# Deeper kv ring, later halve and reduce slots, and the residual expert weights moved from GpSimd to VectorE

A Trainium2 kernel in raw Bass, reviewed for correctness before it was run.

## The reference

~~~python
import numpy as np
import jax
import jax.numpy as jnp
def _softmax(x, axis=-1):
    return jax.nn.softmax(x, axis=axis)
def _gelu(x):
    return jax.nn.gelu(x, approximate=True)
def _silu(x):
    return jax.nn.silu(x)
def _sigmoid(x):
    return jax.nn.sigmoid(x)
def _layernorm(x, axis=-1, eps=1e-05):
    m = jnp.mean(x, axis=axis, keepdims=True)
    v = jnp.var(x, axis=axis, keepdims=True)
    return (x - m) / jnp.sqrt(v + eps)
def _scatter_add(tgt, idx, src, axis=0):
    return tgt.at[idx].add(src)
def _segment_sum(src, seg, n):
    return jax.ops.segment_sum(src, seg, n)
kernel_name = 'mk_flamingo_gated_d1_seqx_r8_472787'
def setup_inputs(seed: int=0):
    np.random.seed(seed)
    _w = jnp.asarray
    def _rec_inputs():
        import jax
        import jax.numpy as jnp
        _rk = jax.random.key(seed)
        x = -0.0002928 + 1 * jax.random.normal(jax.random.fold_in(_rk, 1), (16, 128, 256), jnp.float32)
        _lenS = 128 - jax.random.randint(jax.random.fold_in(_rk, 7), (16,), 0, max(1, 128 // 4) + 1, jnp.int32)
        _lenS2 = 128 - jax.random.randint(jax.random.fold_in(_rk, 8), (16,), 0, max(1, 128 // 4) + 1, jnp.int32)
        fside_S2_0 = -0.00337071 + 1.01897 * jax.random.normal(jax.random.fold_in(_rk, 11), (128,), jnp.float32)
        _ctx_2048P = jax.random.normal(jax.random.fold_in(_rk, 12), (16, 16, 256), jnp.float32)
        _ctx_2048c = jax.random.dirichlet(jax.random.fold_in(_rk, 512), 0.3 * jnp.ones((16,), jnp.float32), (16, 128))
        _ctx_2048t = jnp.einsum('bsk,bkd->bsd', _ctx_2048c, _ctx_2048P)
        _ctx_2048t = _ctx_2048t * jax.lax.rsqrt(jnp.mean(jnp.square(_ctx_2048t)) + 1e-12) * 0.953939
        ctx_2048 = 0.000675642 + 1.00031 * (_ctx_2048t + 0.3 * jax.random.normal(jax.random.fold_in(_rk, 612), (16, 128, 256), jnp.float32))
        _g = jax.random.normal(jax.random.fold_in(_rk, 9001), (2, 1), jnp.float32)
        _g = jnp.sign(_g) * jnp.maximum(jnp.abs(_g), 1.0) + (_g == 0) * 1.0
        g_xattn = _g[0]
        g_ffn = _g[1]
        return (x, fside_S2_0, ctx_2048, g_xattn, g_ffn)
    x, fside_S2_0, ctx_2048, g_xattn, g_ffn = _rec_inputs()
    def _L0_xattn_setup():
        import jax, jax.numpy as jnp
        import numpy as np
        key = jax.random.key(seed)
        ks = jax.random.split(key, 5)
        B, D, L, NH = (2, 128, 256, 8)
        H = D // NH
        return {'v': jax.random.normal(ks[0], (B, D, L), jnp.float32), 'k': jax.random.normal(ks[1], (H, L), jnp.float32) * 0.1, 'bias': jax.random.normal(ks[2], (D,), jnp.float32), 'x1': jax.random.normal(ks[3], (B, D, L), jnp.float32), 'x2': jax.random.normal(ks[4], (B, D, L), jnp.float32), 'num_heads': NH}
    _L0_xattn_all = _L0_xattn_setup()
    _L0_xattn_in = {k: v for k, v in _L0_xattn_all.items() if k in ('k',)}
    del _L0_xattn_all
    def _L0_ffn_setup():
        import jax, jax.numpy as jnp
        import numpy as np
        K_TOP = 2
        key = jax.random.key(seed)
        k0, k1, k2 = jax.random.split(key, 3)
        B, S, D, E, F = (4, 256, 256, 8, 256)
        x = jax.random.normal(k0, (B, S, D), dtype=jnp.float32)
        Wr = jax.random.normal(k1, (D, E), dtype=jnp.float32) * 0.02
        We = jax.random.normal(k2, (E, D, F), dtype=jnp.float32) * 0.02
        be = jnp.zeros((E, F), dtype=jnp.float32)
        return {'x': x, 'Wr': Wr, 'We': We, 'be': be}
    _L0_ffn_all = _L0_ffn_setup()
    _L0_ffn_in = {k: v for k, v in _L0_ffn_all.items() if k in ('Wr', 'We', 'be')}
    del _L0_ffn_all
    return {'x': x, 'fside_S2_0': fside_S2_0, 'ctx_2048': ctx_2048, 'g_xattn': g_xattn, 'g_ffn': g_ffn, 'L0_xattn_k': _L0_xattn_in['k'], 'L0_ffn_Wr': _L0_ffn_in['Wr'], 'L0_ffn_We': _L0_ffn_in['We'], 'L0_ffn_be': _L0_ffn_in['be']}
def reference(x, fside_S2_0, ctx_2048, g_xattn, g_ffn, L0_xattn_k, L0_ffn_Wr, L0_ffn_We, L0_ffn_be):
    import jax
    import jax.numpy as jnp
    def _L0_xattn_ref(v, k, bias, x1, x2, num_heads):
        import jax, jax.numpy as jnp
        import numpy as np
        B, D, L = v.shape
        H = D // num_heads
        fft_size = 2 * L
        vr = v.reshape(B, H, num_heads, L)
        x1r = x1.reshape(B, H, num_heads, L)
        x2r = x2.reshape(B, H, num_heads, L)
        kv = vr[:, :, :, None, :] * x2r[:, :, None, :, :]
        k_f = jnp.fft.rfft(k.astype(jnp.float32), n=fft_size)
        y = jnp.fft.irfft(jnp.fft.rfft(kv, n=fft_size) * k_f[None, :, None, None, :], n=fft_size)[..., :L]
        skip = bias.astype(jnp.float32).reshape(H, num_heads)[None, :, :, None, None]
        y = y + kv * skip
        out = jnp.einsum('bhijl,bhil->bhjl', y, x1r)
        return out.reshape(B, D, L)
    def _L0_ffn_ref(x, Wr, We, be):
        import jax, jax.numpy as jnp
        import numpy as np
        K_TOP = 2
        logits = jnp.einsum('bsd,de->bse', x, Wr)
        w, sel = jax.lax.top_k(logits, K_TOP)
        w = jax.nn.softmax(w, axis=-1)
        E = We.shape[0]
        gate = jnp.einsum('bsk,bske->bse', w, jax.nn.one_hot(sel, E, dtype=w.dtype))
        out = jnp.zeros(x.shape[:2] + (We.shape[2],), dtype=x.dtype)
        for e in range(E):
            out = out + gate[..., e:e + 1] * (jnp.einsum('bsd,df->bsf', x, We[e]) + be[e])
        return out
    x = x + jnp.tanh(g_xattn[0]) * _L0_xattn_ref(_layernorm(x, axis=-1), L0_xattn_k, fside_S2_0, ctx_2048, ctx_2048, 8)
    x = x + jnp.tanh(g_ffn[0]) * _L0_ffn_ref(_layernorm(x, axis=-1), L0_ffn_Wr, L0_ffn_We, L0_ffn_be)
    return x
_drawn_inputs = setup_inputs
def setup_inputs(seed=0):
    import zlib
    import numpy as np
    out = dict(_drawn_inputs(seed))
    spreads = {'L0_ffn_be': (0.0, 0.459)}
    factors = {}
    for name, (base, spread) in spreads.items():
        noise = np.random.default_rng([zlib.crc32(name.encode()), seed]).standard_normal(out[name].shape)
        drawn = base * np.exp(spread * noise) if base else spread * noise
        out[name] = jnp.asarray(drawn.astype(out[name].dtype))
    for name, factor in factors.items():
        out[name] = (out[name] * factor).astype(out[name].dtype)
    return out
~~~

## The kernel before

This version passed the check below.

~~~python
import concourse.bass as bass
from concourse import mybir
from concourse.alu_op_type import AluOpType as ALU
from contextlib import ExitStack
F32 = mybir.dt.float32
F32R = mybir.dt.float32r
U32 = mybir.dt.uint32
ACT = mybir.ActivationFunctionType
P = 128
B, S, L = 16, 128, 256
H = 16
J = S // H
E, F = 8, 256
TOP = 2
EPS = 1e-5
BG = 4
G = B // BG
LB = L // P
PAIR = J * J
HALF = 2
BH = BG // HALF
QUADS = 4
QH = H // QUADS
UNITS = BG * E // 2
KPAD = P + L
LAG = 17
SLOTS = H + LAG + G * UNITS
WCH = 8
WCW = LB * E * F // WCH
def due(slot, at, later=0):
    g, h = divmod(slot - later, H)
    return (g + at[1],) if h == at[0] and 0 <= g + at[1] < G else ()
def unit_at(slot):
    k = slot - H - LAG
    return (divmod(k, UNITS),) if 0 <= k < G * UNITS else ()
AT_STATS, AT_ROOT, AT_SCALES, AT_NORM = (0, 1), (4, 1), (6, 1), (6, 1)
AT_PRODUCTS, AT_V, AT_C, AT_SKIP, AT_TERM, AT_XT = (9, 1), (9, 1), (11, 1), (13, 1), (13, 1), (6, 0)
AT_LAST_HALVE, AT_LAST_REDUCE = (0, -1), (1, -1)
AT_MIX, AT_RESIDUAL, AT_ROOT1, AT_NORM1 = (4, -1), (4, -1), (5, -1), (7, -1)
AT_XN, AT_ROUND, AT_REST = (9, -1), (9, -1), (9, -1)
AT_ROUTE, AT_TOP, AT_GATES = (12, -1), (12, -1), (13, -1)
AT_GATES_T, AT_BIAS0, AT_START0, AT_BIAS1, AT_START1 = (15, -1), (0, -2), (1, -2), (2, -2), (2, -2)
def due(slot, at, later=0):
    g, h = divmod(slot - later, H)
    return (g + at[1],) if h == at[0] and 0 <= g + at[1] < G else ()
def unit_at(slot):
    k = slot - H - LAG
    return (divmod(k, UNITS),) if 0 <= k < G * UNITS else ()
V, C, SKIP, MIX, XN = "v", "ctx", "skip", "mix", "xn"
TURNS = [(V, 0), (C, 0), (SKIP, 0)]
for _slot in range(SLOTS):
    for _kind, _at in ((MIX, AT_MIX), (XN, AT_XN), (V, AT_V), (C, AT_C), (SKIP, AT_SKIP)):
        TURNS += [(_kind, _g) for _g in due(_slot, _at)]
def turn_count(kind, g, c):
    return HALF * TURNS.index((kind, g)) + c + 1
def build(nc, x, bias, ctx_in, g_xattn, g_ffn, toep_in, wr, we, be, out):
    es = ExitStack()
    with es:
        def sb(name, shape, dt=F32):
            return es.enter_context(nc.sbuf_tensor(name, shape, dt))
        def sem(name):
            return es.enter_context(nc.semaphore(name))
        def bank(name, shape):
            return es.enter_context(nc.psum_tensor(name, shape, F32))
        ident = sb("ident", [P, P])
        head_ones = sb("head_ones", [P, P])
        toep = sb("toep", [P, H, L])
        we_f = sb("we_f", [P, LB, E, F])
        we_hi = sb("we_hi", [P, LB, E, F], F32R)
        we_lo = sb("we_lo", [P, LB, E, F], F32R)
        wr_f = sb("wr_f", [P, LB, E])
        wr_hi = sb("wr_hi", [P, LB, E], F32R)
        wr_lo = sb("wr_lo", [P, LB, E], F32R)
        be_sb = sb("be_sb", [E, F])
        bias_sb = sb("bias_sb", [P, 1])
        bias_g = sb("bias_g", [P, 1])
        g_raw = sb("g_raw", [P, 2])
        g_tanh = sb("g_tanh", [P, 2])
        g_half = sb("g_half", [P, 2])
        eps = sb("eps", [P, 1])
        iota_e = sb("iota_e", [P, E])
        x_sb = sb("x_sb", [P, B * L])
        stats = sb("stats", [P, B, 6])
        mv = sb("mv", [P, B, 2])
        sd = sb("sd", [P, B])
        rstd = sb("rstd", [P, B])
        shift = sb("shift", [P, B])
        ctx_sb = sb("ctx_sb", [P, BG, L])
        v_sb = sb("v_sb", [P, BG, L])
        w_sb = sb("w_sb", [P, BG, L])
        t_sb = sb("t_sb", [P, BG, L])
        xt_sb = sb("xt_sb", [P, BG, L])
        vT = sb("vT", [P, 2, LB, BG, S])
        cT = sb("cT", [P, 2, LB, BG, S])
        kv = sb("kv", [P, 4, LB * BG, J, J])
        z_sb = sb("z_sb", [P, 2, QH, LB * BG, J, J])
        z4 = sb("z4", [P, 2, QH, LB * BG, J // 2, J])
        z2 = sb("z2", [P, QH, LB * BG, J // 4, J])
        mixT = sb("mixT", [P, LB * BG, H, J])
        x1 = sb("x1", [P, BG, L])
        stats1 = sb("stats1", [P, BG, 6])
        mv1 = sb("mv1", [P, BG, 2])
        sd1 = sb("sd1", [P, BG])
        rstd1 = sb("rstd1", [P, BG])
        xn = sb("xn", [P, BG, L])
        xnT_hi = sb("xnT_hi", [P, 2, BG, LB, S], F32R)
        xnT_lo = sb("xnT_lo", [P, 2, BG, LB, S], F32R)
        logits = sb("logits", [P, BG, E])
        top8 = sb("top8", [P, BG, 8])
        idx8 = sb("idx8", [P, BG, 8], U32)
        idxf = sb("idxf", [P, BG, TOP])
        diff = sb("diff", [P, BG])
        tdiff = sb("tdiff", [P, BG])
        wts = sb("wts", [P, BG, TOP])
        gk = sb("gk", [P, TOP, BG, E])
        gate = sb("gate", [P, 2, BG, E])
        gateT = sb("gateT", [E, BG, S])
        acc = sb("acc", [P, 2, BG, F])
        Y = [bank(f"Y{n}", [P, LB * BG, PAIR]) for n in range(3)]
        M = [bank(f"M{n}", [P, 2, F]) for n in range(2)]
        T = [bank(f"T{n}", [P, 4, P]) for n in range(2)]
        R = bank("R", [P, 512])
        x_in, ctx_s = [sem(f"x_loaded{g}") for g in range(G)], sem("ctx_loaded")
        toep_s = [sem(f"toep_loaded{q}") for q in range(QUADS)]
        we_in, small_in, g_in = sem("we_loaded"), sem("small_loaded"), sem("gains_loaded")
        ident0, ident_s = sem("ident_zeroed"), sem("ident_ready")
        ones0, ones1, ones_s = sem("ones_filled"), sem("ones_cut"), sem("head_ones_ready")
        iota_s, eps_s, tanh_s, gains_s = sem("iota_ready"), sem("eps_ready"), sem("tanh_ready"), sem("gains_ready")
        we_hi_s, we_lo_s = sem("we_hi_ready"), sem("we_lo_ready")
        wr_hi_s, wr_lo_s = sem("wr_hi_ready"), sem("wr_lo_ready")
        stats_s, mv_s, sd_s = sem("stats_ready"), sem("mean_var_ready"), sem("sd_ready")
        rstd_s, shift_s = sem("rstd_ready"), sem("shift_ready")
        v_s, w_s, t_s, xt_s = sem("v_ready"), sem("w_ready"), sem("bias_term_ready"), sem("xt_ready")
        turn_s = sem("turn_ready")
        vcT_s = sem("vT_cT_ready")
        kv_s, y_s, z_s = sem("kv_ready"), sem("y_ready"), sem("z_ready")
        z4_s, z2_s, mixT_s = sem("z4_ready"), sem("z2_ready"), sem("mixT_ready")
        x1_s, stats1_s, mv1_s = sem("x1_ready"), sem("stats1_ready"), sem("mean_var1_ready")
        sd1_s, rstd1_s, xn_s = sem("sd1_ready"), sem("rstd1_ready"), sem("xn_ready")
        xhi_s, xlo_s = sem("xnT_hi_ready"), sem("xnT_lo_ready")
        logit_s, lcopy_s, top_s, idx_s = sem("logits_ready"), sem("logits_copied"), sem("top_ready"), sem("index_ready")
        idxf_s, diff_s, tdiff_s, wts_s = sem("idxf_ready"), sem("diff_ready"), sem("tdiff_ready"), sem("weights_ready")
        gk_s, gate_s = sem("gate_parts_ready"), sem("gate_ready")
        gT_s, gTc_s, zb_s = sem("gateT_in_psum"), sem("gateT_ready"), sem("expert_bias_ready")
        start_s, acc_s, add_s = sem("acc_started"), sem("acc_half_added"), sem("unit_added")
        m_s = sem("unit_ready")
        out_s = [[sem(f"out_stored{n}_{b}") for b in range(BG)] for n in range(2)]
        def after(eng, s, n):
            if n > 0:
                eng.wait_ge(s, n)
        def half(t, c):
            return t[:, BH * c:BH * (c + 1)].rearrange("p b l -> p (b l)")
        def piece(t, n):
            return t[:].rearrange("p n e f -> p (n e f)")[:, WCW * n:WCW * (n + 1)]
        block = es.enter_context(nc.Block())
        @block.sync
        def _(sp):
            def load_x(g):
                sp.dma_start(x_sb[:, g * BG * L:(g + 1) * BG * L].rearrange("p (b l) -> p b l", l=L),
                             x[g * BG:(g + 1) * BG].rearrange("b s l -> s b l")).then_inc(x_in[g], 16)
            def load_ctx(g):
                after(sp, t_s, HALF * g)
                sp.dma_start(ctx_sb[:], ctx_in[g * BG:(g + 1) * BG].rearrange("b s l -> s b l")).then_inc(ctx_s, 16)
            def load_toep(q):
                sp.dma_start(toep[:, QH * q:QH * (q + 1), :], toep_in[:, QH * q:QH * (q + 1), :]).then_inc(toep_s[q], 16)
            load_x(0)
            load_ctx(0)
            load_toep(0)
            load_toep(1)
            load_x(1)
            load_toep(2)
            load_toep(3)
            for n in range(LB):
                sp.dma_start(we_f[:, n], we[:, P * n:P * (n + 1)].rearrange("e p f -> p e f")).then_inc(we_in, 16)
            for g in range(2, G):
                load_x(g)
            load_ctx(1)
            for slot in range(SLOTS):
                for g in due(slot, AT_TERM, 2):
                    if g + 1 < G:
                        load_ctx(g + 1)
                for g, u in unit_at(slot):
                    if u % (UNITS // BG) == UNITS // BG - 1:
                        b = u // (UNITS // BG)
                        sp.wait_ge(add_s, UNITS * g + u + 1)
                        sp.dma_start(out[g * BG + b], acc[:, g % 2, b, :]).then_inc(out_s[g % 2][b], 16)
            for g in (G - 2, G - 1):
                for b in range(BG):
                    sp.wait_ge(out_s[g % 2][b], 16 * (g // 2 + 1))
        @block.gpsimd
        def _(pool):
            pool.memset(ident[:], 0.0).then_inc(ident0, 1)
            pool.wait_ge(ident0, 1)
            pool.affine_select(out=ident[:], in_=ident[:], compare_op=ALU.not_equal, fill=1.0, base=0,
                               pattern=[[-1, P]], channel_multiplier=1).then_inc(ident_s, 1)
            pool.memset(head_ones[:], 1.0).then_inc(ones0, 1)
            pool.wait_ge(ones0, 1)
            pool.affine_select(out=head_ones[:], in_=head_ones[:], compare_op=ALU.is_ge, fill=0.0, base=0,
                               pattern=[[-J, H], [0, J]], channel_multiplier=1).then_inc(ones1, 1)
            pool.wait_ge(ones1, 1)
            pool.affine_select(out=head_ones[:], in_=head_ones[:], compare_op=ALU.is_ge, fill=0.0, base=J - 1,
                               pattern=[[J, H], [0, J]], channel_multiplier=-1).then_inc(ones_s, 1)
            pool.iota(iota_e[:], [[1, E]], base=0, channel_multiplier=0,
                      allow_small_or_imprecise_dtypes=True).then_inc(iota_s, 1)
            def pairs(g, h):
                if h == 0:
                    pool.wait_ge(vcT_s, 4 * g + 4)
                after(pool, y_s, H * g + h - 3)
                s = slice(J * h, J * (h + 1))
                vi = vT[:, g % 2, :, :, s].rearrange("p n b i -> p (n b) i").unsqueeze(3).broadcast_to([P, LB * BG, J, J])
                cj = cT[:, g % 2, :, :, s].rearrange("p n b i -> p (n b) i").unsqueeze(2).broadcast_to([P, LB * BG, J, J])
                pool.tensor_tensor(kv[:, h % 4], vi, cj, ALU.mult).then_inc(kv_s, 1)
            def halve(g, q):
                pool.wait_ge(z_s, H * g + QH * (q + 1))
                after(pool, z2_s, QUADS * g + q - 1)
                z = z_sb[:, q % 2].rearrange("p h n i j -> p (h n) (i j)")
                o = z4[:, q % 2].rearrange("p h n i j -> p (h n) (i j)")
                pool.tensor_tensor(o, z[:, :, 0:PAIR // 2], z[:, :, PAIR // 2:], ALU.add).then_inc(z4_s, 1)
            def add_bias_term(g, c):
                pool.wait_ge(t_s, HALF * g + c + 1)
                after(pool, x1_s, HALF * g)
                pool.tensor_tensor(half(xt_sb, c), x_sb[:, (g * BG + BH * c) * L:(g * BG + BH * (c + 1)) * L],
                                   half(t_sb, c), ALU.add).then_inc(xt_s, 1)
            for slot in range(G * H + 1):
                g, h = divmod(slot, H)
                if g < G:
                    pairs(g, h)
                for q in range(QUADS):
                    for p in due(slot, (QH * (q + 1) + 1, 0) if q < QUADS - 1 else AT_LAST_HALVE):
                        halve(p, q)
                for c in range(HALF):
                    for p in due(slot, AT_XT, c):
                        add_bias_term(p, c)
                if 1 <= slot <= WCH:
                    n = slot - 1
                    pool.wait_ge(we_hi_s, n + 1)
                    pool.tensor_tensor(piece(we_lo, n), piece(we_f, n), piece(we_hi, n), ALU.subtract).then_inc(we_lo_s, 1)
        @block.scalar
        def _(act):
            act.dma_start(g_raw[:, 0:1], g_xattn.partition_broadcast(P)).then_inc(g_in, 16)
            act.dma_start(g_raw[:, 1:2], g_ffn.partition_broadcast(P)).then_inc(g_in, 16)
            act.dma_start(bias_sb[:], bias.rearrange("(s o) -> s o", o=1)).then_inc(g_in, 16)
            act.dma_start(wr_f[:], wr.rearrange("(n p) e -> p n e", p=P)).then_inc(small_in, 16)
            act.dma_start(be_sb[:], be).then_inc(small_in, 16)
            act.wait_ge(g_in, 48)
            act.activation(g_tanh[:], g_raw[:], ACT.Tanh).then_inc(tanh_s, 1)
            def root(g):
                o = slice(BG * g, BG * (g + 1))
                act.wait_ge(eps_s, 1)
                act.wait_ge(mv_s, BG * (g + 1))
                act.activation(sd[:, o], mv[:, o, 1], ACT.Sqrt, bias=eps[:]).then_inc(sd_s, 1)
            def normalise(g):
                act.wait_ge(shift_s, g + 1)
                if g > 0:
                    act.wait_ge(turn_s, turn_count(V, g - 1, 1))
                    act.wait_ge(w_s, HALF * g)
                for b in range(BG):
                    n = g * BG + b
                    act.activation(v_sb[:, b], x_sb[:, n * L:(n + 1) * L], ACT.Identity,
                                   bias=shift[:, n:n + 1], scale=rstd[:, n:n + 1]).then_inc(v_s, 1)
            def keep(kind, dst, g, c):
                act.wait_ge(turn_s, turn_count(kind, g, c))
                after(act, kv_s, H * (g - 1))
                after(act, z_s, H * (g - 1))
                act.activation(dst[:, g % 2, :, BH * c:BH * (c + 1), :],
                               T[c][:].rearrange("p (n b) s -> p n b s", n=LB), ACT.Copy).then_inc(vcT_s, 1)
            def root1(g, c):
                o = slice(BH * c, BH * (c + 1))
                act.wait_ge(mv1_s, BG * g + BH * (c + 1))
                after(act, rstd1_s, HALF * g)
                act.activation(sd1[:, o], mv1[:, o, 1], ACT.Sqrt, bias=eps[:]).then_inc(sd1_s, 1)
            def round_xn(g, c):
                act.wait_ge(turn_s, turn_count(XN, g, c))
                after(act, m_s, UNITS * (g - 1))
                act.activation(xnT_hi[:, g % 2, BH * c:BH * (c + 1)].rearrange("p b n s -> p (b n) s"), T[c][:],
                               ACT.Copy).then_inc(xhi_s, 1)
            def logistic(g):
                act.wait_ge(diff_s, g + 1)
                act.activation(tdiff[:], diff[:], ACT.Tanh, scale=0.5).then_inc(tdiff_s, 1)
            def keep_gates(g):
                act.wait_ge(gT_s, g + 1)
                after(act, zb_s, HALF * g)
                act.activation(gateT[:], R[0:E, :].rearrange("e (b s) -> e b s", b=BG), ACT.Copy).then_inc(gTc_s, 1)
            root(0)
            normalise(0)
            for kind, dst in ((V, vT), (C, cT)):
                for c in range(HALF):
                    keep(kind, dst, 0, c)
            for slot in range(SLOTS):
                for g in due(slot, AT_ROOT1):
                    root1(g, 0)
                    root1(g, 1)
                for g in due(slot, AT_ROOT):
                    root(g)
                for g in due(slot, AT_NORM):
                    normalise(g)
                for g in due(slot, AT_ROUND):
                    round_xn(g, 0)
                    round_xn(g, 1)
                for g in due(slot, AT_TOP):
                    logistic(g)
                for g in due(slot, AT_V):
                    keep(V, vT, g, 0)
                    keep(V, vT, g, 1)
                for g in due(slot, AT_C):
                    keep(C, cT, g, 0)
                    keep(C, cT, g, 1)
                for g in due(slot, AT_GATES_T):
                    keep_gates(g)
                if slot == 0:
                    act.wait_ge(we_in, 16 * LB)
                    for n in range(WCH):
                        act.activation(piece(we_hi, n), piece(we_f, n), ACT.Copy).then_inc(we_hi_s, 1)
                    act.wait_ge(small_in, 32)
                    act.activation(wr_hi[:], wr_f[:], ACT.Copy).then_inc(wr_hi_s, 1)
        @block.tensor
        def _(pe):
            pe.wait_ge(ident_s, 1)
            def claim(kind, g, c):
                n = TURNS.index((kind, g)) - 1
                if n >= 0:
                    before, p = TURNS[n]
                    if before == V:
                        pe.wait_ge(vcT_s, 4 * p + c + 1)
                    elif before == C:
                        pe.wait_ge(vcT_s, 4 * p + HALF + c + 1)
                    elif before == SKIP:
                        pe.wait_ge(t_s, HALF * p + c + 1)
                    elif before == MIX:
                        pe.wait_ge(x1_s, HALF * p + c + 1)
                    else:
                        pe.wait_ge(xlo_s, HALF * p + c + 1)
            def turn4(c, blocks):
                for n, block_ in enumerate(blocks):
                    last = pe.transpose(T[c][:, n, :], block_, ident[:])
                last.then_inc(turn_s, 1)
            def transpose_v(g, c):
                pe.wait_ge(v_s, BG * g + BH * (c + 1))
                claim(V, g, c)
                turn4(c, [v_sb[:, b, P * n:P * (n + 1)] for n in range(LB) for b in range(BH * c, BH * (c + 1))])
            def transpose_c(g, c):
                pe.wait_ge(ctx_s, 16 * (g + 1))
                claim(C, g, c)
                turn4(c, [ctx_sb[:, b, P * n:P * (n + 1)] for n in range(LB) for b in range(BH * c, BH * (c + 1))])
            def sum_heads(g, c):
                if g == 0:
                    pe.wait_ge(ones_s, 1)
                pe.wait_ge(w_s, HALF * g + c + 1)
                claim(SKIP, g, c)
                pe.matmul(T[c][:].rearrange("p n s -> p (n s)"), head_ones[:], half(w_sb, c),
                          start=True, stop=True).then_inc(turn_s, 1)
            def conv(g, h):
                if g == 0 and h % QH == 0:
                    pe.wait_ge(toep_s[h // QH], 16)
                pe.wait_ge(kv_s, H * g + h + 1)
                after(pe, z_s, H * g + h - 2)
                y = Y[(H * g + h) % 3][:].rearrange("p n q -> p (n q)")
                m = kv[:, h % 4].rearrange("p n i j -> p (n i j)")
                lower = BG * PAIR
                pe.matmul(y, toep[:, h, 0:P], m, start=True, stop=False)
                pe.matmul(y[:, lower:], toep[:, h, P:L], m[:, 0:lower], start=False, stop=True).then_inc(y_s, 1)
            def unit(g, u):
                b, e = u // (E // 2), 2 * (u % (E // 2))
                if g == 0 and u == 0:
                    pe.wait_ge(we_lo_s, WCH)
                after(pe, add_s, UNITS * g + u - 1)
                o = M[u % 2][:]
                for n in range(LB):
                    pe.matmul(o, xnT_hi[:, g % 2, b, n], we_hi[:, n, e:e + 2], start=(n == 0), stop=False)
                    pe.matmul(o, xnT_hi[:, g % 2, b, n], we_lo[:, n, e:e + 2], start=False, stop=False)
                    last = pe.matmul(o, xnT_lo[:, g % 2, b, n], we_hi[:, n, e:e + 2], start=False, stop=(n == LB - 1))
                last.then_inc(m_s, 1)
            def transpose_mix(g, c):
                pe.wait_ge(mixT_s, QUADS * (g + 1))
                claim(MIX, g, c)
                turn4(c, [mixT[:, n * BG + b].rearrange("p h j -> p (h j)")
                                     for b in range(BH * c, BH * (c + 1)) for n in range(LB)])
            def transpose_xn(g, c):
                pe.wait_ge(xn_s, BG * g + BH * (c + 1))
                claim(XN, g, c)
                turn4(c, [xn[:, b, P * n:P * (n + 1)] for b in range(BH * c, BH * (c + 1)) for n in range(LB)])
            def route(g):
                if g == 0:
                    pe.wait_ge(wr_lo_s, 1)
                pe.wait_ge(xlo_s, HALF * (g + 1))
                after(pe, start_s, HALF * g)
                for b in range(BG):
                    terms = [(x_, w_, n) for n in range(LB) for x_ in (xnT_hi, xnT_lo) for w_ in (wr_hi, wr_lo)]
                    for t, (x_, w_, n) in enumerate(terms):
                        last = pe.matmul(R[:, E * b:E * (b + 1)], x_[:, g % 2, b, n], w_[:, n], start=(t == 0), stop=(t == len(terms) - 1))
                last.then_inc(logit_s, 1)
            def transpose_gates(g):
                pe.wait_ge(gate_s, g + 1)
                for b in range(BG):
                    last = pe.matmul(R[0:E, S * b:S * (b + 1)], gate[:, g % 2, b], ident[:], start=True, stop=True)
                last.then_inc(gT_s, 1)
            def expert_bias(g, c):
                if g == 0:
                    pe.wait_ge(small_in, 32)
                pe.wait_ge(gTc_s, g + 1)
                after(pe, start_s, HALF * g + c)
                for b in range(BH):
                    last = pe.matmul(R[:, F * b:F * (b + 1)], gateT[:, BH * c + b], be_sb[:], start=True, stop=True)
                last.then_inc(zb_s, 1)
            for turn in (transpose_v, transpose_c, sum_heads):
                for c in range(HALF):
                    turn(0, c)
            for slot in range(SLOTS):
                g, h = divmod(slot, H)
                if g < G:
                    conv(g, h)
                for at, turn in ((AT_MIX, transpose_mix), (AT_XN, transpose_xn), (AT_V, transpose_v), (AT_C, transpose_c),
                                 (AT_SKIP, sum_heads)):
                    for p in due(slot, at):
                        turn(p, 0)
                        turn(p, 1)
                for p in due(slot, AT_ROUTE):
                    route(p)
                for p in due(slot, AT_GATES_T):
                    transpose_gates(p)
                for p in due(slot, AT_BIAS0):
                    expert_bias(p, 0)
                for p in due(slot, AT_BIAS1):
                    expert_bias(p, 1)
                for p, u in unit_at(slot):
                    unit(p, u)
        @block.vector
        def _(dve):
            dve.memset(eps[:], EPS).then_inc(eps_s, 1)
            def row_stats(b):
                dve.bn_stats(stats[:, b], x_sb[:, L * b:L * (b + 1)]).then_inc(stats_s, 1)
                dve.wait_ge(stats_s, b + 1)
                dve.bn_aggr(mv[:, b], stats[:, b]).then_inc(mv_s, 1)
            def scales(g):
                o = slice(BG * g, BG * (g + 1))
                dve.wait_ge(sd_s, g + 1)
                dve.reciprocal(rstd[:, o], sd[:, o]).then_inc(rstd_s, 1)
                dve.wait_ge(rstd_s, g + 1)
                dve.scalar_tensor_tensor(out=shift[:, o], in0=mv[:, o, 0], scalar=-1.0, in1=rstd[:, o],
                                         op0=ALU.mult, op1=ALU.mult).then_inc(shift_s, 1)
            def products(g, c):
                dve.wait_ge(ctx_s, 16 * (g + 1))
                dve.wait_ge(v_s, BG * g + BH * (c + 1))
                if g > 0:
                    dve.wait_ge(turn_s, turn_count(SKIP, g - 1, c))
                dve.scalar_tensor_tensor(out=half(w_sb, c), in0=half(v_sb, c), scalar=bias_g[:], in1=half(ctx_sb, c),
                                         op0=ALU.mult, op1=ALU.mult).then_inc(w_s, 1)
            def bias_term(g, c):
                dve.wait_ge(turn_s, turn_count(SKIP, g, c))
                after(dve, xt_s, HALF * (g - 1) + c + 1)
                dve.tensor_tensor(half(t_sb, c), T[c][:].rearrange("p n s -> p (n s)"),
                                  half(ctx_sb, c), ALU.mult).then_inc(t_s, 1)
            def weigh(g, h):
                dve.wait_ge(y_s, H * g + h + 1)
                q = h // QH
                if h % QH == 0:
                    after(dve, z4_s, QUADS * g + q - 1)
                ci = cT[:, g % 2, :, :, J * h:J * (h + 1)].rearrange("p n b i -> p (n b) i").unsqueeze(3)
                dve.tensor_tensor(z_sb[:, q % 2, h % QH], Y[(H * g + h) % 3][:].rearrange("p n (i j) -> p n i j", i=J),
                                  ci.broadcast_to([P, LB * BG, J, J]), ALU.mult).then_inc(z_s, 1)
            def reduce(g, q):
                dve.wait_ge(z4_s, QUADS * g + q + 1)
                after(dve, mixT_s, QUADS * g + q)
                z = z4[:, q % 2].rearrange("p h n i j -> p (h n) (i j)")
                dve.tensor_tensor(z2[:].rearrange("p h n i j -> p (h n) (i j)"), z[:, :, 0:2 * J], z[:, :, 2 * J:],
                                  ALU.add).then_inc(z2_s, 1)
                dve.wait_ge(z2_s, QUADS * g + q + 1)
                if q == 0 and g > 0:
                    dve.wait_ge(turn_s, turn_count(MIX, g - 1, 1))
                a, b = (z2[:, :, :, i].rearrange("p h n j -> p n h j") for i in range(2))
                dve.tensor_tensor(mixT[:, :, QH * q:QH * (q + 1)], a, b, ALU.add).then_inc(mixT_s, 1)
            def residual(g, c):
                dve.wait_ge(turn_s, turn_count(MIX, g, c))
                dve.wait_ge(xt_s, HALF * g + c + 1)
                after(dve, start_s, HALF * g)
                dve.scalar_tensor_tensor(out=half(x1, c), in0=T[c][:].rearrange("p n s -> p (n s)"),
                                         scalar=g_tanh[:, 0:1], in1=half(xt_sb, c), op0=ALU.mult, op1=ALU.add).then_inc(x1_s, 1)
            def row_stats1(g, c):
                dve.wait_ge(x1_s, HALF * g + c + 1)
                for b in range(BH * c, BH * (c + 1)):
                    dve.bn_stats(stats1[:, b], x1[:, b]).then_inc(stats1_s, 1)
                for b in range(BH * c, BH * (c + 1)):
                    dve.wait_ge(stats1_s, BG * g + b + 1)
                    dve.bn_aggr(mv1[:, b], stats1[:, b]).then_inc(mv1_s, 1)
            def normalise1(g, c):
                o = slice(BH * c, BH * (c + 1))
                dve.wait_ge(sd1_s, HALF * g + c + 1)
                dve.reciprocal(rstd1[:, o], sd1[:, o]).then_inc(rstd1_s, 1)
                dve.wait_ge(rstd1_s, HALF * g + c + 1)
                if g > 0:
                    dve.wait_ge(turn_s, turn_count(XN, g - 1, c))
                for b in range(BH * c, BH * (c + 1)):
                    dve.tensor_scalar(xn[:, b], x1[:, b], mv1[:, b, 0:1], rstd1[:, b:b + 1],
                                      ALU.subtract, ALU.mult).then_inc(xn_s, 1)
            def rest_xn(g, c):
                dve.wait_ge(xhi_s, HALF * g + c + 1)
                o = slice(BH * c, BH * (c + 1))
                dve.tensor_tensor(xnT_lo[:, g % 2, o].rearrange("p b n s -> p (b n) s"), T[c][:],
                                  xnT_hi[:, g % 2, o].rearrange("p b n s -> p (b n) s"), ALU.subtract).then_inc(xlo_s, 1)
            def top_two(g):
                dve.wait_ge(logit_s, g + 1)
                dve.tensor_copy(logits[:], R[:, 0:BG * E].rearrange("p (b e) -> p b e", b=BG)).then_inc(lcopy_s, 1)
                dve.wait_ge(lcopy_s, g + 1)
                for b in range(BG):
                    dve.max(top8[:, b], logits[:, b]).then_inc(top_s, 1)
                for b in range(BG):
                    dve.wait_ge(top_s, BG * g + b + 1)
                    dve.max_index(idx8[:, b], top8[:, b], logits[:, b]).then_inc(idx_s, 1)
                dve.tensor_tensor(diff[:], top8[:, :, 0], top8[:, :, 1], ALU.subtract).then_inc(diff_s, 1)
                dve.wait_ge(idx_s, BG * (g + 1))
                dve.tensor_copy(idxf[:], idx8[:, :, 0:TOP]).then_inc(idxf_s, 1)
            def gates(g):
                dve.wait_ge(tdiff_s, g + 1)
                for k in range(TOP):
                    dve.tensor_scalar(wts[:, :, k], tdiff[:], g_half[:, k:k + 1], g_half[:, 0:1], ALU.mult, ALU.add).then_inc(wts_s, 1)
                dve.wait_ge(idxf_s, g + 1)
                dve.wait_ge(wts_s, TOP * (g + 1))
                for b in range(BG):
                    for k in range(TOP):
                        dve.tensor_scalar(gk[:, k, b], iota_e[:], idxf[:, b, k:k + 1], wts[:, b, k:k + 1],
                                          ALU.is_equal, ALU.mult).then_inc(gk_s, 1)
                dve.wait_ge(gk_s, BG * TOP * (g + 1))
                after(dve, add_s, UNITS * (g - 1))
                dve.tensor_tensor(gate[:, g % 2], gk[:, 0], gk[:, 1], ALU.add).then_inc(gate_s, 1)
            def start(g, c):
                dve.wait_ge(zb_s, HALF * g + c + 1)
                for b in range(BH * c, BH * (c + 1)):
                    after(dve, out_s[g % 2][b], 16 * (g // 2))
                dve.tensor_tensor(half(acc[:, g % 2], c), R[:], half(x1, c), ALU.add).then_inc(start_s, 1)
            def add(g, u):
                b, e = u // (E // 2), 2 * (u % (E // 2))
                dve.wait_ge(m_s, UNITS * g + u + 1)
                dve.wait_ge(start_s, HALF * g + u // (UNITS // HALF) + 1)
                after(dve, add_s, UNITS * g + u)
                dve.scalar_tensor_tensor(out=acc[:, g % 2, b], in0=M[u % 2][:, 0], scalar=gate[:, g % 2, b, e:e + 1], in1=acc[:, g % 2, b],
                                         op0=ALU.mult, op1=ALU.add).then_inc(acc_s, 1)
                dve.wait_ge(acc_s, UNITS * g + u + 1)
                dve.scalar_tensor_tensor(out=acc[:, g % 2, b], in0=M[u % 2][:, 1], scalar=gate[:, g % 2, b, e + 1:e + 2], in1=acc[:, g % 2, b],
                                         op0=ALU.mult, op1=ALU.add).then_inc(add_s, 1)
            dve.wait_ge(x_in[0], 16)
            for b in range(BG):
                row_stats(b)
            dve.wait_ge(tanh_s, 1)
            dve.tensor_tensor(bias_g[:], bias_sb[:], g_tanh[:, 0:1], ALU.mult).then_inc(gains_s, 1)
            for k, sign in enumerate((0.5, -0.5)):
                dve.tensor_scalar(g_half[:, k:k + 1], g_tanh[:, 1:2], sign, None, ALU.mult).then_inc(gains_s, 1)
            scales(0)
            dve.wait_ge(gains_s, 3)
            for step in (products, bias_term):
                for c in range(HALF):
                    step(0, c)
            for slot in range(SLOTS):
                g, h = divmod(slot, H)
                if g < G:
                    weigh(g, h)
                for b in range(BG):
                    for p in due(slot, AT_STATS, b):
                        if b == 0:
                            dve.wait_ge(x_in[p], 16)
                        row_stats(BG * p + b)
                for q in range(QUADS):
                    for p in due(slot, (QH * (q + 1) + 2, 0) if q < QUADS - 1 else AT_LAST_REDUCE):
                        reduce(p, q)
                for c in range(HALF):
                    for p in due(slot, AT_RESIDUAL):
                        residual(p, c)
                    for p in due(slot, AT_RESIDUAL, c):
                        row_stats1(p, c)
                    for p in due(slot, AT_NORM1):
                        normalise1(p, c)
                for p in due(slot, AT_SCALES):
                    scales(p)
                for c in range(HALF):
                    for p in due(slot, AT_REST):
                        rest_xn(p, c)
                    for p in due(slot, AT_PRODUCTS, c):
                        products(p, c)
                    for p in due(slot, AT_TERM, c):
                        bias_term(p, c)
                for p in due(slot, AT_TOP):
                    top_two(p)
                for p in due(slot, AT_GATES):
                    gates(p)
                for p in due(slot, AT_START0):
                    start(p, 0)
                for p in due(slot, AT_START1):
                    start(p, 1)
                for p, u in unit_at(slot):
                    add(p, u)
                if slot == 4:
                    dve.wait_ge(wr_hi_s, 1)
                    dve.tensor_tensor(wr_lo[:], wr_f[:], wr_hi[:], ALU.subtract).then_inc(wr_lo_s, 1)
                    dve.wait_ge(iota_s, 1)
def kernel(x, fside_S2_0, ctx_2048, g_xattn, g_ffn, L0_xattn_k, L0_ffn_Wr, L0_ffn_We, L0_ffn_be):
    import numpy as np
    import concourse.bacc as bacc
    from concourse.bass_utils import run_bass_kernel_spmd
    kpad = np.zeros((H, KPAD), np.float32)
    kpad[:, P:] = np.asarray(L0_xattn_k)
    toep = np.lib.stride_tricks.sliding_window_view(kpad, L, axis=1)[:, P:0:-1].transpose(1, 0, 2)
    arrays = {"x": x, "bias": fside_S2_0, "ctx": ctx_2048, "g_xattn": g_xattn, "g_ffn": g_ffn, "toep": toep,
              "wr": L0_ffn_Wr, "we": L0_ffn_We, "be": L0_ffn_be}
    arrays = {f"in_{n}": np.ascontiguousarray(a) for n, a in arrays.items()}
    nc = bacc.Bacc("TRN2", target_bir_lowering=False, num_devices=1)
    args = [nc.dram_tensor(n, a.shape, mybir.dt.from_np(a.dtype), kind="ExternalInput").ap() for n, a in arrays.items()]
    out = nc.dram_tensor("out_0", (B, S, F), F32, kind="ExternalOutput").ap()
    build(nc, *args, out)
    r = run_bass_kernel_spmd(nc, [arrays], core_ids=[0])
    return r.results[0]["out_0"]
~~~

## The change

The change gives GpSimd more room to run ahead of the convolution matmuls by widening the `kv` ring from four slots to `KVS = 8`. It replaces the special-cased slots of `halve` and `reduce` with a uniform rule: each quad is halved seven slots after it begins and reduced at six. It also takes the eight `we_lo` subtractions off GpSimd and spreads them over even VectorE slots 4 to 18, with `wr_lo` following at slot 20.

~~~diff
--- before.py
+++ after.py
@@ -24,8 +24,9 @@
 UNITS = BG * E // 2
 KPAD = P + L
 LAG = 17
 SLOTS = H + LAG + G * UNITS
+KVS = 8
 WCH = 8
 WCW = LB * E * F // WCH
 def due(slot, at, later=0):
     g, h = divmod(slot - later, H)
@@ -34,9 +35,9 @@
     k = slot - H - LAG
     return (divmod(k, UNITS),) if 0 <= k < G * UNITS else ()
 AT_STATS, AT_ROOT, AT_SCALES, AT_NORM = (0, 1), (4, 1), (6, 1), (6, 1)
 AT_PRODUCTS, AT_V, AT_C, AT_SKIP, AT_TERM, AT_XT = (9, 1), (9, 1), (11, 1), (13, 1), (13, 1), (6, 0)
-AT_LAST_HALVE, AT_LAST_REDUCE = (0, -1), (1, -1)
+HALVE_LATER, REDUCE_LATER = 7, 6
 AT_MIX, AT_RESIDUAL, AT_ROOT1, AT_NORM1 = (4, -1), (4, -1), (5, -1), (7, -1)
 AT_XN, AT_ROUND, AT_REST = (9, -1), (9, -1), (9, -1)
 AT_ROUTE, AT_TOP, AT_GATES = (12, -1), (12, -1), (13, -1)
 AT_GATES_T, AT_BIAS0, AT_START0, AT_BIAS1, AT_START1 = (15, -1), (0, -2), (1, -2), (2, -2), (2, -2)
@@ -91,9 +92,9 @@
         t_sb = sb("t_sb", [P, BG, L])
         xt_sb = sb("xt_sb", [P, BG, L])
         vT = sb("vT", [P, 2, LB, BG, S])
         cT = sb("cT", [P, 2, LB, BG, S])
-        kv = sb("kv", [P, 4, LB * BG, J, J])
+        kv = sb("kv", [P, KVS, LB * BG, J, J])
         z_sb = sb("z_sb", [P, 2, QH, LB * BG, J, J])
         z4 = sb("z4", [P, 2, QH, LB * BG, J // 2, J])
         z2 = sb("z2", [P, QH, LB * BG, J // 4, J])
         mixT = sb("mixT", [P, LB * BG, H, J])
@@ -204,13 +205,13 @@
                       allow_small_or_imprecise_dtypes=True).then_inc(iota_s, 1)
             def pairs(g, h):
                 if h == 0:
                     pool.wait_ge(vcT_s, 4 * g + 4)
-                after(pool, y_s, H * g + h - 3)
+                after(pool, y_s, H * g + h - KVS + 1)
                 s = slice(J * h, J * (h + 1))
                 vi = vT[:, g % 2, :, :, s].rearrange("p n b i -> p (n b) i").unsqueeze(3).broadcast_to([P, LB * BG, J, J])
                 cj = cT[:, g % 2, :, :, s].rearrange("p n b i -> p (n b) i").unsqueeze(2).broadcast_to([P, LB * BG, J, J])
-                pool.tensor_tensor(kv[:, h % 4], vi, cj, ALU.mult).then_inc(kv_s, 1)
+                pool.tensor_tensor(kv[:, h % KVS], vi, cj, ALU.mult).then_inc(kv_s, 1)
             def halve(g, q):
                 pool.wait_ge(z_s, H * g + QH * (q + 1))
                 after(pool, z2_s, QUADS * g + q - 1)
                 z = z_sb[:, q % 2].rearrange("p h n i j -> p (h n) (i j)")
@@ -220,22 +221,18 @@
                 pool.wait_ge(t_s, HALF * g + c + 1)
                 after(pool, x1_s, HALF * g)
                 pool.tensor_tensor(half(xt_sb, c), x_sb[:, (g * BG + BH * c) * L:(g * BG + BH * (c + 1)) * L],
                                    half(t_sb, c), ALU.add).then_inc(xt_s, 1)
-            for slot in range(G * H + 1):
+            for slot in range(G * H + HALVE_LATER):
                 g, h = divmod(slot, H)
                 if g < G:
                     pairs(g, h)
                 for q in range(QUADS):
-                    for p in due(slot, (QH * (q + 1) + 1, 0) if q < QUADS - 1 else AT_LAST_HALVE):
+                    for p in due(slot, (QH * q, 0), HALVE_LATER):
                         halve(p, q)
                 for c in range(HALF):
                     for p in due(slot, AT_XT, c):
                         add_bias_term(p, c)
-                if 1 <= slot <= WCH:
-                    n = slot - 1
-                    pool.wait_ge(we_hi_s, n + 1)
-                    pool.tensor_tensor(piece(we_lo, n), piece(we_f, n), piece(we_hi, n), ALU.subtract).then_inc(we_lo_s, 1)
         @block.scalar
         def _(act):
             act.dma_start(g_raw[:, 0:1], g_xattn.partition_broadcast(P)).then_inc(g_in, 16)
             act.dma_start(g_raw[:, 1:2], g_ffn.partition_broadcast(P)).then_inc(g_in, 16)
@@ -354,9 +351,9 @@
                     pe.wait_ge(toep_s[h // QH], 16)
                 pe.wait_ge(kv_s, H * g + h + 1)
                 after(pe, z_s, H * g + h - 2)
                 y = Y[(H * g + h) % 3][:].rearrange("p n q -> p (n q)")
-                m = kv[:, h % 4].rearrange("p n i j -> p (n i j)")
+                m = kv[:, h % KVS].rearrange("p n i j -> p (n i j)")
                 lower = BG * PAIR
                 pe.matmul(y, toep[:, h, 0:P], m, start=True, stop=False)
                 pe.matmul(y[:, lower:], toep[:, h, P:L], m[:, 0:lower], start=False, stop=True).then_inc(y_s, 1)
             def unit(g, u):
@@ -558,9 +555,9 @@
                         if b == 0:
                             dve.wait_ge(x_in[p], 16)
                         row_stats(BG * p + b)
                 for q in range(QUADS):
-                    for p in due(slot, (QH * (q + 1) + 2, 0) if q < QUADS - 1 else AT_LAST_REDUCE):
+                    for p in due(slot, (QH * q, 0), REDUCE_LATER):
                         reduce(p, q)
                 for c in range(HALF):
                     for p in due(slot, AT_RESIDUAL):
                         residual(p, c)
@@ -586,9 +583,13 @@
                 for p in due(slot, AT_START1):
                     start(p, 1)
                 for p, u in unit_at(slot):
                     add(p, u)
-                if slot == 4:
+                if 4 <= slot < 4 + 2 * WCH and slot % 2 == 0:
+                    n = (slot - 4) // 2
+                    dve.wait_ge(we_hi_s, n + 1)
+                    dve.tensor_tensor(piece(we_lo, n), piece(we_f, n), piece(we_hi, n), ALU.subtract).then_inc(we_lo_s, 1)
+                if slot == 4 + 2 * WCH:
                     dve.wait_ge(wr_hi_s, 1)
                     dve.tensor_tensor(wr_lo[:], wr_f[:], wr_hi[:], ALU.subtract).then_inc(wr_lo_s, 1)
                     dve.wait_ge(iota_s, 1)
 def kernel(x, fside_S2_0, ctx_2048, g_xattn, g_ffn, L0_xattn_k, L0_ffn_Wr, L0_ffn_We, L0_ffn_be):
~~~

## The check

The check is the build for the chip, then a run in the instruction-level simulator with its race detector on. The run must end, and the outputs must be finite and agree with the reference within bounds. The ways it can end:

A. it passes
B. a data race: two accesses to the same memory (SBUF, PSUM or DRAM) that nothing orders, a PSUM bank conflict among them
C. a semaphore race: a wait that different increments can meet, or an increment or clear that is not ordered with a wait and can change what the wait sees
D. deadlock or hang: instructions wait on each other for ever, whether the build finds the cycle, the simulator stops, or the run times out
E. NaN or inf turns up in an output or on the way
F. wrong values: finite, but they differ from the reference by more than the check allows
G. a read of memory that was never written or still holds another tile's data, or an access out of bounds
H. the build refuses the kernel: no space, an operand or instruction that the hardware rules do not allow, or a check of the builder such as low-precision accumulation
I. the chip stops the program with an error

## The review, before the run

**kv ring.** `pairs` writes `kv[:, h % KVS]` and `conv` reads the same index. H = 16 is a multiple of 8, so item k = 16g+h always lands in slot k % 8. The previous user is item k-8, whose second matmul raises `y_s` to k-7. The wait `after(pool, y_s, H * g + h - KVS + 1)` asks for exactly k-7. `conv` still waits for `kv_s` ≥ k+1. Safe.

**GpSimd further ahead.** `keep` overwrites `vT` and `cT` of group g-2 only after `kv_s` and `z_s` reach 16(g-1). `pairs(g, 0)` waits for `vcT_s` ≥ 4g+4. Neither depended on the old distance.

**z_sb and z4.**
- `halve(g,q)` now falls at Pool slot 16g+4q+7 and `reduce(g,q)` at VectorE slot 16g+4q+6. Both are monotone in (g,q), so the counts of `z4_s`, `z2_s` and `mixT_s` keep their meaning.
- `halve` waits for `z_s` ≥ 16g+4q+4, which is the whole quad, and for `z2_s` ≥ 4g+q-1, which is the read of the same z4 half two quads back.
- `weigh` at h % 4 == 0 waits for `z4_s` ≥ 4g+q-1, which covers the reuse of `z_sb`.
- The last halve is at slot 67, inside `range(G * H + HALVE_LATER)` = 71. The last reduce is at 66, below SLOTS = 97.

**Deadlock.** This is the place of least trust, because `reduce` sits one slot before its `halve`.
- VectorE at 16g+4q+6 waits on Pool slot 16g+4q+7. There `pairs` goes first and needs `y_s` ≥ 16g+4q, convolutions that need `z_s` only up to 16g+4q-3. VectorE has already done that.
- For q = 0, Pool slot 16g+6 runs `add_bias_term(g,0)` first. It needs `x1_s` ≥ 2g from `residual(g-1)` at VectorE slot 16g+4, before the reduce at 16g+6.
- For q = 3, the reduce is at 16(g+1)+2 and the halve at Pool slot 16(g+1)+3. Pool must pass `vcT_s` for group g+1, kept by ScalarE at slots 16g+9 and 16g+11. It also needs `y_s` ≥ 16g+12. Neither needs the blocked reduce.
- `weigh(g+1,0)` needs `halve(g,2)` at Pool slot 16g+15. `weigh(g+1,4)` needs `halve(g,3)`, already required by the reduce at slot +2.
- `transpose_mix(g)` at PE slot 16(g+1)+4 still follows the last reduce. `reduce(g+1,0)` waits for its turn at 16(g+1)+6. The order in `TURNS` does not change, so `claim` still matches the PE program.

**we_lo and wr_lo.**
- The condition gives slots 4, 6, …, 18, so n runs 0 to 7 and `we_lo_s` reaches WCH = 8. PE asks for that at slot 33.
- VectorE waits for `we_hi_s` ≥ n+1. ScalarE produces all eight pieces in slot 0, after its `we_in` wait, and of VectorE's work that needs only the prelude. `we_f` is ordered through the same chain.
- `wr_lo` at slot 20 precedes `route(0)` at PE slot 28. The `iota_s` wait precedes `gates(0)` at VectorE slot 29.
- The operand form, float32 minus float32r into float32r on VectorE, is the one `wr_lo` already used, and the arithmetic is unchanged.
- GpSimd loses only its `we_hi_s` wait. Its other reads have their own waits.

**Space.** The old tensors total about 196,676 bytes per partition and the new ones about 204,868, since `kv` grows by 8,192. The Trainium skill's page "SBUF — State Buffer" puts usable space near 208 KiB, or 212,992 bytes. It fits. PSUM is untouched at eight banks.

**Leftovers.** `AT_LAST_HALVE` and `AT_LAST_REDUCE` have no remaining use. Negative slots in `due` give g = -1 and return nothing.

Chances: A 93%, B 2%, C 1%, D 2%, E 0.3%, F 0.5%, G 0.4%, H 0.7%, I 0.1%.

Forecast: A

## The result

The version passed the check.

## Which parts matter

Each of these was run through the same check:

- the change without its part at lines 208 to 212 (from `after(pool, y_s, H * g + h - 3)`) of the kernel before: read memory that it had not written, or went out of bounds ("RuntimeError: Attempt to read data for sbuf tensor kv (id: 36) accessed memory that's uninitialized")
- the change without its part at lines 234 to 358 (from `if 1 <= slot <= WCH:`) of the kernel before: failed with a data race ("RaceCondition: Single-core race (core 0) / WRITE(kv) without proper synchronization with prior op READ(kv) which is PE instruction #27, but this WRITE is only synchronized with PE instructions through #26. / Prior Instruction I-547 :  PE Matmult wait:S[z_ready]>=2 out=[dt.float32@Y1_set:[[512, 128], [1, 512]]] in=[dt.float32@kv_set:[[4096, 128], [1, 512]], dt.float32@toep_set+1024:[[4096, 128], [1, 128]]] start_tensor_calc=True stop_tensor_calc=False tile_size=(128, 128) tile_position=(0, 0) ")

## Why

The version passed, so what follows explains why each risky place holds. Two runs with a part left out test the `kv` ring. The rest comes from counting lines.

**The ring is one agreement between writer, reader and wait.** `pairs` writes `kv[:, h % KVS]`, `conv` reads `m = kv[:, h % KVS]`, and the reuse wait is `after(pool, y_s, H * g + h - KVS + 1)`. For item k = 16g + h, the previous user of the slot is item k-8. Its second matmul raises `y_s` to k-7, which is the value waited for. Sixteen is a multiple of 8, so the slot is k % 8 across groups too.

With the old lines kept in `pairs`, slots 4 to 7 are never written. `conv(0, 0)` to `conv(0, 3)` read slots 0 to 3, and `conv(0, 4)` is the first to read slot 4. That run stopped on "accessed memory that's uninitialized" for `kv`.

With `h % 4` kept in `conv` (that run also keeps GpSimd's `we_lo` code), the run ended in a race on `kv`. The reported matmul waits for `z_ready` ≥ 2 and reads `toep` at offset 1024 = 4 × 256, so it is the first matmul of `conv(0, 4)`, reading slot 0. The next writer of slot 0 is `pairs(0, 8)`, whose own wait covers only `conv(0, 0)`. `halve(0, 0)`, one Pool slot earlier, has waited for `z_s` ≥ 4 and so covers `conv(0, 3)`. This fits the message: 18 matmuls and transposes precede the slots, each `conv` adds two, so `conv(0, 3)` ends at #26 and `conv(0, 4)` starts at #27.

**The later halve and reduce.** `halve(g, q)` sits at Pool slot 16g+4q+7 and `reduce(g, q)` at VectorE slot 16g+4q+6. In VectorE's code, the quad's last `weigh`, at slot 16g+4q+3, precedes the `reduce`. The `halve` it waits for needs `z_s` ≥ 16g+4q+4, which is then already reached. The `pairs` in front of that `halve` needs `y_s` ≥ 16g+4q. Those convolutions need `z_s` only up to 16g+4q-3.

A `REDUCE_LATER` of 2 would put VectorE's wait before the `weigh` that the `halve` needs, and both engines would stop (not run). Leaving the Pool loop at `G * H + 1` would end it at slot 64. The last `halve` is at slot 67, so `reduce(3, 3)` would wait for ever (not run).

**Reuse of `z_sb` and `z4`.** Both sequences remain monotone in (g, q), so the old counts keep their meaning. `weigh` waits for `z4_s` ≥ 4g+q-1 and `halve` for `z2_s` ≥ 4g+q-1, each two quads back.

**The moved `we_lo`.** Slots 4, 6, …, 18 give n = 0 to 7, so `we_lo_s` reaches 8. PE's `unit(0, 0)` asks for 8 at slot 33. `wr_lo` at VectorE slot 20 precedes `route(0)` at PE slot 28. The wait on `iota_s` precedes `gates(0)` at slot 29. Had the pieces been placed after slot 33, VectorE would wait in `add(0, 0)` for a unit that itself waits for the pieces (not run).

**Space.** `kv` grows by 8,192 bytes per partition, to a total of 204,868. The build accepted it.

**Not settled.** No run leaves out the new slots of `halve` and `reduce` alone, or the VectorE `we_lo` block alone. The margins there rest on the counts above and on the pass.

## On a chip

The pass does not show that the move pays off in time on a chip: the Trainium skill's page "SBUF — State Buffer" says a VectorE instruction with two SBUF inputs, as the `we_lo` subtractions are, contends with a GpSimd instruction that reads SBUF, and the later one blocks fully. That costs time and not correctness. How closely the simulator's float32r rounding matches the chip's rests on nothing shown.

## The review in hindsight

The forecast was right. The deciding step for the ring was "The previous user is item k-8, whose second matmul raises `y_s` to k-7", together with the checks that the wait asks for exactly that value and that `conv` uses the same index. Both partial runs break that agreement, from the writer's side and from the reader's side, and both fail on `kv`.

The review gave the least trust to the `reduce` that stands one slot before its `halve`, and closed it by placing each wait in code order: `pairs` needs `y_s` ≥ 16g+4q, convolutions that need `z_s` only to 16g+4q-3, "VectorE has already done that". The runs do not isolate this place, so the pass supports the argument without testing its margins. The byte totals recompute to the same numbers. No real flaw was found.

## What to carry to other kernels

When the depth of a hand-synchronised ring changes, check the allocation, the writer's index, the reader's index and the reuse wait together. Here an old writer index left slots unwritten, and an old reader index made a race, because the writer's wait covered a different item from the one being read. A write can also be ordered further than its own wait says, through an earlier wait on the same engine, so work out which item is really covered before reading a race report.
